# A change to a kernel

A Trainium2 kernel in raw Bass. Each change is traced through the code before it is run; then its result is given, and at the end why.

## The inputs

From the reference program:

~~~python
kernel_name = 'mk_decoder_preln_d1_seqx_r4_fae1e5'
~~~

The reference program's inputs, by name, type and shape:

~~~text
x: float32 [2, 1024, 256]
ctx_768: float32 [2, 154, 192]
L0_attn_Wq: float32 [256, 256]
L0_attn_bq: float32 [256]
L0_attn_Wk: float32 [256, 256]
L0_attn_bk: float32 [256]
L0_attn_Wv: float32 [256, 256]
L0_attn_bv: float32 [256]
L0_attn_Wo: float32 [256, 256]
L0_attn_bo: float32 [256]
L0_xattn_w_q: float32 [256, 1024]
L0_xattn_w_k: float32 [192, 1024]
L0_xattn_w_v: float32 [192, 1024]
L0_xattn_w_o: float32 [1024, 256]
L0_xattn_b_o: float32 [256]
L0_ffn_w_router: float32 [16, 256]
L0_ffn_gate_up_proj: float32 [16, 256, 1024]
L0_ffn_down_proj: float32 [16, 512, 256]
L0_ffn_w_gate: float32 [512, 256]
L0_ffn_w_up: float32 [512, 256]
L0_ffn_w_down: float32 [256, 512]
~~~

## The kernel

This version passes the check below. Parts that the changes do not touch are left out, as marked.

~~~python
from contextlib import ExitStack
import numpy as np
import concourse.bass as bass
from concourse import mybir
F32 = mybir.dt.float32
BF16 = mybir.dt.bfloat16
F32R = mybir.dt.float32r
U32 = mybir.dt.uint32
I32 = mybir.dt.int32
ALU = mybir.AluOpType
ACT = mybir.ActivationFunctionType
AX = mybir.AxisListType
P = 128
B, S, C = 2, 1024, 256
CB = 4
CT = CB * P
NCH = B * S // CT
FC = C // P
NBLK = B * S // P
EPS = 1e-5
NEG = -1.0e30
H, HD = 16, 16
GH = 4
NG = B * H // GH
VW = 32
SELF_SCALE = HD ** -0.5
Q_PART = (0, 0, 0, 1, 1, 2)
K_PART = (0, 1, 2, 0, 1, 0)
NPROD = len(Q_PART)
RUNS = ((0, 3), (3, 2), (5, 1))
KROWS = NPROD * HD
KROWS_M = KROWS + 3
QB = S // P
STEPS = [(qc, kb) for qc in range(S // CT) for kb in [*range(qc * CB, (qc + 1) * CB), *range(qc * CB)]]
NST = len(STEPS)
UNITS = [(h, qb) for h in range(GH) for qb in (0,1,2,3,4,5,6,7)]
NU = len(UNITS)
UNITS_AT = {2: 4, 3: 4, 4: 4, 5: 4, 6: 4, 7: 4, 8: 4, 9: 4}
UNIT_STEPS = list(UNITS_AT)
assert sum(UNITS_AT.values()) == NU
SPLIT_STEP = UNIT_STEPS[-1] + 1
TURN_STEP = (CB + 1, 1)
TURNS = NU + 3
P_SLOTS, S_SLOTS = 8, 3
XH, XD = 16, 64
SK, CD = 154, 192
CK = CD // 2
PAIRS = XH // 2
PK = 2 * SK
KC = 103
NKC = 3
XI = XH * XD
XSCALE = XD ** -0.5
XU = PAIRS * CB
T_LAG, PV_LAG = 3, 5
E, F = 16, 512
FF = F // P
WS = 4
NT = B * S // P + E - 1
NTT = NT + NT % 2
assert NT % 2 == 1 and NT % WS == WS - 1
def bcast_rows(v):
    return v.rearrange("(o n) -> o n", o=1).to_broadcast((P, v.shape[0]))
def build(nc, x, ctxT, wq, bq, wk, bk, wv, bv, wo, bo, wqx, wkx, wvx, wox, box, wr, wgu, wdn, wsg, wsu, wsd, out):
    parts_d = nc.dram_tensor("qk_parts", (3, 2, B, C, S), BF16, kind="Internal").ap()
    vx_d = nc.dram_tensor("cross_values", (B, SK, XI), F32, kind="Internal").ap()
    xg_d = nc.dram_tensor("expert_rows_in", (NT * P, C), F32, kind="Internal").ap()
    yg_d = nc.dram_tensor("expert_rows_out", (NT * P, C), F32, kind="Internal").ap()
    with ExitStack() as ctx:
        def sb(name, shape, dt=F32, where=ctx):
            return where.enter_context(nc.sbuf_tensor(name, shape, dt))
        def sem(name):
            return ctx.enter_context(nc.semaphore(name))
        x_all = sb("x_all", [P, NBLK, C])
        ident = sb("ident", [P, P])
# ... lines 76 to 78 left out
        before = sb("before", [P, P], BF16)
# ... lines 80 to 137 left out
                wsd_h, wsd_l = sb("wsd_h", [P, FF, C], F32R, late), sb("wsd_l", [P, FF, C], F32R, late)
                wr_hl = sb("wr_hl", [P, FC, 2 * E], F32R, late)
        with ExitStack() as moe:
            sgl = sb("sgl", [P, 2, CT], F32, moe)
            prod = sb("prod", [P, 2, CT], F32, moe)
            shT_h = sb("shT_h", [P, FF, CT], F32R, moe)
            shT_l = sb("shT_l", [P, FF, CT], F32R, moe)
            xnT_h = sb("xnT_h", [P, FC, B * S], F32R, moe)
            xnT_l = sb("xnT_l", [P, FC, B * S], F32R, moe)
            lgT = sb("lgT", [2 * E, B * S], F32, moe)
            lg_all = sb("lg_all", [P, NBLK, E], F32, moe)
            mx = sb("mx", [P, NBLK], F32, moe)
            emx = sb("emx", [P, NBLK], F32, moe)
# ... lines 151 to 160 left out
            ends = sb("ends", [P, E], F32, moe)
# ... lines 162 to 166 left out
            eotf = sb("eotf", [1, NTT], F32, moe)
            eot = sb("eot", [1, NTT], I32, moe)
            used = sb("used", [1, NTT], F32, moe)
            usedn = sb("usedn", [1, 2], F32, moe)
            filled = sb("filled", [1, 2], I32, moe)
            act_s = [sb(f"act{s}", [P, FF, P], F32, moe) for s in range(2)]
            hT = [sb(f"hT{s}", [P, FF, P], F32, moe) for s in range(2)]
            yo = [sb(f"yo{s}", [P, C], F32, moe) for s in range(2)]
            xgT = [sb(f"xgT{s}", [P, FC, P], F32, moe) for s in range(2)]
            xg = [sb(f"xg{s}", [P, C], F32, moe) for s in range(WS)]
            wgu_s = [sb(f"wgu{s}", [P, FC, 2 * F], F32, moe) for s in range(WS)]
            wdn_s = [sb(f"wdn{s}", [P, FF, C], F32, moe) for s in range(WS)]
        ps = ctx.enter_context(nc.psum_tensor("ps", [P, 8, 512], F32))
        passed_wait = {e: sem(f"passed_{e}") for e in ("dve", "pool", "pe")}
        def wait_apart(eng, name, which, value):
            eng.wait_ge(which, value)
            eng.sem_inc(passed_wait[name], 1)
        class Use:
            def __init__(self, n, slot):
                self.n, self.slot = n, slot
        def use_before(j):
            return Use(j, j % 2)
        def units_of(k):
            first = sum(n for kk, n in UNITS_AT.items() if kk < k)
            return range(first, first + UNITS_AT[k])
        def use_of(g, s, what, u=0, last=False):
            before_out = units_of(TURN_STEP[0])[-1] + 1
            j = {"unit": u + (u >= before_out), "out0": before_out, "max": NU + 1, "out1": NU + 2}[what]
            if last:
                j = {"out0": 0, "out1": 1}[what]
            return Use(g * TURNS + (NU + 1 + j), (NU + 1 + s * TURNS + j) % 2)
        MT_ALL = NU + 1 + (NG - 1) * TURNS + 2 + 2
        class Chain:
            def __init__(self, eng, name):
                self.eng, self.sem, self.base, self.n = eng, sem(name), 0, 0
            def add(self, ins):
                ins.then_inc(self.sem, 1)
                self.n += 1
            def wait(self):
                self.eng.wait_ge(self.sem, self.base + self.n)
            def wait_apart(self, name):
                wait_apart(self.eng, name, self.sem, self.base + self.n)
            def turn(self, i, per):
                self.start, self.per = self.base + self.n, per
                self.base, self.n = i * per + self.start, 0
            def turned(self, turns):
                assert self.n == self.per, (self.n, self.per)
                self.base, self.n = self.start + turns * self.per, 0
# ... lines 215 to 245 left out
        wox_done, x2_ready, xn3_ready, lg_ready = sem("wox_done"), sem("x2_ready"), sem("xn3_ready"), sem("lg_ready")
        mxl_ready, exp_ready, oh_ready, rank_ready, tno_ready = sem("mxl_ready"), sem("exp_ready"), sem("oh_ready"), sem("rank_ready"), sem("tno_ready")
        xs_ready, pos_ready, eot_ready, scattered = sem("xs_ready"), sem("pos_ready"), sem("eot_ready"), sem("scattered")
        gs_ready, us_ready, gs_silu, hs_ready, us_taken, ds_ready, ds_taken = (sem(n) for n in ("gs_ready", "us_ready", "gs_silu", "hs_ready", "us_taken", "ds_ready", "ds_taken"))
        w_in = [sem(f"w_in{s}") for s in range(WS)]
        xg_in = [sem(f"xg_in{s}") for s in range(WS)]
        te_ready, xgT_ready, ge_ready, ue_ready, silu_ready, he_ready, de_ready, yo_ready = (sem(n) for n in ("te_ready", "xgT_ready", "ge_ready", "ue_ready", "silu_ready", "he_ready", "de_ready", "yo_ready"))
        yo_out = [sem(f"yo_out{s}") for s in range(2)]
        gathered = [sem(f"gathered{n}") for n in range(4)]
        filled_ready = sem("filled_ready")
        out_ready, stored = sem("out_ready"), sem("stored")
        block = ctx.enter_context(nc.Block())
        @block.sync
        def _(sp):
            def rows(w):
                return w.rearrange("(t p) n -> p t n", p=P)
            def load_context_and_weights():
# ... lines 263 to 268 left out
                for n, b_ in enumerate((bq, bk)):
                    sp.dma_start(bqk[:, 2 * n:2 * n + 2], b_.rearrange("(t p) -> p t", p=P), allow_slow_non_contiguous=True).then_inc(in_qkv, 16)
                sp.dma_start(bv_s[:], bcast_rows(bv)).then_inc(in_qkv, 16)
                sp.dma_start(bo_s[:], bcast_rows(bo)).then_inc(in_rest, 16)
# ... lines 273 to 276 left out
                for t in range(NT):
                    sp.dma_start(xg_d[t * P:(t + 1) * P, :], zeros[:]).then_inc(zero_rows, 16)
                for t in range(E, NT):
                    sp.dma_start(yg_d[t * P:(t + 1) * P, :], zeros[:]).then_inc(zero_rows, 16)
            def store_parts(b, cc):
                c = b * 2 + cc
                for j, (ready, done) in enumerate(((hi_ready, hi_out), (mid_ready, mid_out), (lo_ready, lo_out))):
                    for qk in range(2):
                        dst = parts_d[j, qk, bass.ds(b, 1), :, bass.ds(cc * CT, CT)].rearrange("o (m p) t -> p (o m) t", p=P)
                        if qk == 0:
                            sp.wait_ge(ready, c + 1)
                        sp.dma_start(dst, qp[:, j, 2 * qk:2 * qk + 2, :]).then_inc(done, 16)
            def load_stacks(g, s):
                for part, st, qk in ((Q_PART, qst, 0), (K_PART, kst, 1)):
                    for j, n in RUNS:
                        if qk == 0:
                            src = parts_d[part[j]:part[j] + 1, qk].to_broadcast((n, B, C, S))
                        else:
                            src = parts_d[part[j]:part[j] + n, qk]
                        src = src.rearrange("a b (g d h) t -> a (b g) d (h t)", h=GH, d=HD)[:, bass.ds(g, 1)]
                        sp.dma_start(st[s][HD * j:HD * (j + n), :, :].rearrange("p h t -> p (h t)"),
                                     src.rearrange("a o d n -> a (o d) n")).then_inc(q_in[s], 16)
            def load_shift(g, s):
                sp.wait_ge(shift_ready, g + 1)
                for j in range(3):
                    sp.dma_start(qst[s][KROWS + j:KROWS + j + 1, :, :].rearrange("o h (b q) -> o (h b) q", q=P),
                                 nmp[:, j, :]).then_inc(shift_in[s], 16)
# ... lines 304 to 313 left out
            for done in (hi_out, mid_out, lo_out):
                sp.wait_ge(done, 32 * (NCH // 2 + 2))
            load_stacks(0, 0)
            store_parts(1, 1)
            load_stacks(1, 1)
            for done in (hi_out, mid_out, lo_out):
                sp.wait_ge(done, 32 * (NCH + 1))
            load_shift(0, 0)
            load_shift(1, 1)
# ... lines 323 to 335 left out
            with sp.Fori(0, B) as b:
# ... lines 337 to 339 left out
                for rows_, c, h, k0 in (((0, KC), 0, 0, 0), ((0, SK - KC), 1, 0, KC), ((SK - KC, KC), 1, 1, 0),
                                        ((0, SK - r), 2, 1, r)):
                    n = rows_[1] - rows_[0]
                    sp.dma_start(vx[rows_[0]:rows_[1], :, c, XD * h:XD * h + XD], src[k0:k0 + n, :, h, :]).then_inc(vx_in, 16)
                del r
            sp.wait_ge(eot_ready, 1)
            sp.wait_ge(scattered, 16 * NBLK)
            def load_tile(t, s):
                e = sp.value_load(eot[0:1, bass.ds(t, 1)], min_val=0, max_val=E - 1)
                row = sp.snap(t)
                sp.dma_start(xg[s][:], xg_d.rearrange("(t p) c -> t p c", p=P)[bass.ds(row, 1)].rearrange("o p c -> (o p) c")).then_inc(xg_in[s], 16)
                sp.dma_start(wgu_s[s][:], wgu[bass.ds(e, 1)].rearrange("o (t p) n -> p (o t) n", p=P)).then_inc(w_in[s], 16)
                sp.dma_start(wdn_s[s][:], wdn[bass.ds(e, 1)].rearrange("o (t p) n -> p (o t) n", p=P)).then_inc(w_in[s], 16)
            for s in range(WS):
                if s == WS - 1:
                    sp.wait_ge(ds_taken, NCH + 1)
                load_tile(s, s)
            with sp.Fori(1, NT // WS) as i:
                for s in range(WS):
                    sp.wait_ge(de_ready, i * WS + (s + 1 - WS))
                    load_tile(i * WS + s, s)
            for t in range(NT // WS * WS, NT):
                sp.wait_ge(de_ready, t + 1 - WS)
                load_tile(t, t % WS)
            for n in range(4):
                sp.wait_ge(out_ready, n + 1)
                sp.dma_start(out.rearrange("b (k p) c -> p (b k) c", p=P)[:, 4 * n:4 * n + 4, :], x_all[:, 4 * n:4 * n + 4, :]).then_inc(stored, 16)
            sp.wait_ge(stored, 64)
            for s in range(2):
                sp.wait_ge(yo_out[s], 16 * ((NT + 1 - s) // 2 + 1))
        @block.gpsimd
        def _(pool):
            chain = Chain(pool, "pool_chain")
            def do(ins):
                chain.add(ins)
                chain.wait()
            def tri(t, op, fill, base=0):
                return pool.affine_select(out=t[:], in_=t[:], compare_op=op, fill=fill, base=base,
                                          pattern=[[-1, P]], channel_multiplier=1)
            def powers(ready, done, turn):
                wait_apart(pool, "pool", ready, turn + 1)
                do(pool.tensor_scalar(vpe[:], mv[:, :, 1], EPS, None, ALU.add))
                pool.tensor_tensor(rstd[:], vpe[:], mhalf[:], ALU.pow).then_inc(done, 1)
            do(pool.memset(zeros[:], 0.0))
            pool.sem_inc(ready_zero, 1)
# ... lines 385 to 417 left out
            def copy_values(g, s):
                src = v_all[:].rearrange("p b g k n -> p (b g) k n")[:, bass.ds(g, 1)].rearrange("p o k (h d) -> p (o k) h d", h=GH)
                pool.tensor_copy(vp[s][:, :, :, 0:HD], src).then_inc(vp_ready[s], 1)
# ... lines 421 to 478 left out
        def _(act):
# ... lines 480 to 502 left out
            def exps(g, k):
                qc, kb = STEPS[k]
                n = (qc + 1) * CT - max(qc * CT, kb * P)
                act.wait_ge(pv_done, g * NST + (k + 1))
                for h in range(GH):
                    v = k * GH + h
                    act.wait_ge(s_ready, g * (NST * GH) + (v + 1))
                    act.activation(probs[:, v % P_SLOTS, 0:n], ps[:, 4 + v % S_SLOTS, 0:n], ACT.Exp, scale=SELF_SCALE).then_inc(p_ready, 1)
# ... lines 511 to 513 left out
            def copy_output(g, qc):
                act.wait_ge(pv_done, g * NST + ((CB, NST)[qc] + 2))
                act.copy(osb[:, qc, :], ps[:, 7, :]).then_inc(o_copied, 1)
            def steps_from_2(g):
                for k in range(2, NST):
                    exps(g, k)
                    if k == CB:
                        copy_output(g, 0)
# ... lines 522 to 540 left out
            with act.Fori(0, NCH) as c:
# ... lines 542 to 544 left out
                for u in range(XU + PV_LAG + 2):
# ... lines 546 to 561 left out
                    if w % CB == CB - 1 and w > 0 and w // CB % 2 == 0 and w // CB < PAIRS:
                        act.wait_ge(ox_ready, c * PAIRS + (w // CB + 1))
                        act.copy(qT[:, w // CB, :], ps[:, 2, :]).then_inc(ox_act, 1)
            def copy_turned(c):
                act.wait_ge(t3_ready, c + 1)
                act.copy(xnT_h[:, :, c * CT:(c + 1) * CT], ps[:, 4 + c % 2 * 2:6 + c % 2 * 2, :]).then_inc(xnT3_ready, 1)
            def silu_shared(c):
                for m in range(FF + 1):
                    if m < FF:
                        act.wait_ge(gs_ready, c * FF + (m + 1))
                        act.wait_ge(hs_ready, c * FF + (m + 1))
                        act.activation(sgl[:, m % 2, :], ps[:, (2, 6)[m % 2], :], ACT.Silu).then_inc(gs_silu, 1)
                    if m >= 1:
                        act.wait_ge(prod_ready, c * FF + m)
                        act.copy(shT_h[:, m - 1, :], prod[:, (m - 1) % 2, :]).then_inc(shh_ready, 1)
            for c in range(2):
                copy_turned(c)
# ... lines 579 to 581 left out
            for n in range(2):
                act.wait_ge(lgT_ready, 2 * n + 2)
                act.copy(lgT[:, 2 * n * CT:2 * (n + 1) * CT], ps[0:2 * E, 2 * n:2 * n + 2, :]).then_inc(lgT_taken, 1)
            silu_shared(1)
            act.wait_ge(mxl_ready, 1)
# ... lines 587 to 592 left out
            for s in range(2):
                act.sem_inc(yo_out[s], 16)
            act.wait_ge(zero_rows, 16 * (2 * NT - E))
            def put_rows(t, s, i1):
                act.wait_ge(de_ready, t + 1)
                act.wait_ge(yo_out[s], i1 * 16)
                act.copy(yo[s][:], ps[:, 6 + s, 0:C]).then_inc(yo_ready, 1)
                dst = yg_d.rearrange("(t p) c -> t p c", p=P)[bass.ds(t, 1)].rearrange("o p c -> (o p) c")
                act.wait_ge(yo_ready, t + 1)
                act.dma_start(dst, yo[s][:]).then_inc(yo_out[s], 16)
            def silu(t, s):
                act.wait_ge(ge_ready, t + 1)
                act.activation(act_s[s][:], ps[:, 2 + 2 * s, :].rearrange("p (f q) -> p f q", f=FF), ACT.Silu).then_inc(silu_ready, 1)
            silu(0, 0)
            with act.Fori(0, NT // 2) as i:
                silu(i * 2 + 1, 1)
                put_rows(i * 2, 0, i + 1)
                silu(i * 2 + 2, 0)
                put_rows(i * 2 + 1, 1, i + 1)
            put_rows(NT - 1, 0, NT // 2 + 1)
        @block.tensor
        def _(pe):
            def mm(out_, lhsT, rhs, start, stop):
                return pe.matmul(out_, lhsT, rhs, start=start, stop=stop, skip_group_check=True)
            pe.wait_ge(in_ctx, 48)
# ... lines 618 to 624 left out
            for n in range(8):
# ... lines 626 to 631 left out
                ins.then_inc(vc_ready, 1)
            def turn_rows(src, bank, done):
                for k in range(CB):
                    for f in range(FC):
                        ins = pe.transpose(ps[:, bank + f, k * P:(k + 1) * P], src(k, f), ident[:])
                ins.then_inc(done, 1)
            pe.wait_ge(ready_const, 1)
            pe.wait_ge(in_qkv, 96)
# ... lines 640 to 657 left out
            def max_unit(use, s, u):
                h, qb = UNITS[u]
                keys = (qb + 1) * P
                slot = 2 * use.slot
                pe.wait_ge(m_taken, use.n + 1)
                lhsT = qst[s][0:KROWS, h, qb * P:(qb + 1) * P]
                for k0 in range(0, keys, 512):
                    n = min(512, keys - k0)
                    mm(ps[:, slot + k0 // 512, 0:n], lhsT, kst[s][0:KROWS, h, k0:k0 + n], True, False)
                d = qb * P
                mm(ps[:, slot + d // 512, d % 512:d % 512 + P], identb[:], maskq[:], False, True).then_inc(m_ready, 1)
            def turn_max(use):
                pe.wait_ge(m_taken, use.n + 2)
                pe.transpose(ps[:, 2 * use.slot, 0:P], nmax[:], ident[:]).then_inc(m_ready, 1)
            def turn_output(use, g, qc):
                pe.wait_ge(o_copied, g * 2 + (qc + 2))
                pe.wait_ge(m_taken, use.n + 1)
                for k in range(CB):
                    ins = pe.transpose(ps[:, 2 * use.slot, k * P:(k + 1) * P], osb[:, qc, k * P:(k + 1) * P], ident[:])
                ins.then_inc(m_ready, 1)
# ... lines 678 to 691 left out
            def values(g, s, k):
                qc, kb = STEPS[k]
                q0 = max(qc * CT, kb * P)
                n = (qc + 1) * CT - q0
                if k in (0, CB):
                    pe.wait_ge(o_copied, g * 2 + (qc + 1))
                pe.wait_ge(p_ready, g * (NST * GH) + (k * GH + GH + S_SLOTS))
                for h in range(GH):
                    ins = mm(ps[VW * h:VW * h + VW, 7, q0 - qc * CT:CT], vp[s][:, kb, h, :], probs[:, (k * GH + h) % P_SLOTS, 0:n],
                             k in (0, CB), k in (CB - 1, NST - 1))
                ins.then_inc(pv_done, 1)
# ... lines 703 to 709 left out
            def first_steps(g, s, i1):
                pe.wait_ge(vp_ready[s], i1)
                pe.wait_ge(shift_in[s], i1 * 48)
                scores(g, s, 0)
# ... lines 714 to 719 left out
                        def some(h):
                            for u in units[len(units) * h // GH:len(units) * (h + 1) // GH]:
                                max_unit(use_of(g, s, "unit", u), 1 - s, u)
# ... lines 723 to 730 left out
            def turn_group(g, s, next_i1):
                steps_from_2(g, s, next_i1)
                first_steps(g + 1, 1 - s, next_i1)
                values(g, s, NST - 1)
                scores(g + 1, 1 - s, 1)
                turn_output(use_of(g, s, "out1"), g, 1)
                values(g + 1, 1 - s, 0)
# ... lines 738 to 750 left out
            def project(c):
                pe.wait_ge(yT_ready, c + 1)
                for k in range(CB):
                    for f in range(FC):
                        ins = mm(ps[:, 2 + c % 2 * 2 + k // 2, k % 2 * C:(k % 2 + 1) * C], yT[c % 2][:, f, k * P:(k + 1) * P], wo_s[:, f, :], f == 0, f == FC - 1)
                ins.then_inc(wo_done, 1)
            def turn_normed(c):
                pe.wait_ge(xn2_ready, c + 1)
                if c >= 1:
                    pe.wait_ge(xnT2_ready, c)
                turn_rows(lambda k, f: xn_all[:, c * CB + k, f * P:(f + 1) * P], 6, t2_ready)
# ... lines 762 to 818 left out
            def turn_for_moe(c):
                pe.wait_ge(xn3_ready, c + 1)
                if c >= 2:
                    pe.wait_ge(xnT3l_ready, c - 1)
                turn_rows(lambda k, f: xn_all[:, c * CB + k, f * P:(f + 1) * P], 4 + c % 2 * 2, t3_ready)
            def shared_expert(c):
                xh = xnT_h[:, :, bass.ds(c * CT, CT)]
                xl = xnT_l[:, :, bass.ds(c * CT, CT)]
                def by_parts(out_, parts, start, stop):
                    for n, (a, b_) in enumerate(parts):
                        ins = mm(out_, a, b_, start and n == 0, stop and n == 2)
                    return ins
                for m in range(FF):
                    pe.wait_ge(gs_silu, c * FF + (m + 1))
                    for f in range(FC):
                        wh, wl = wsg_h[:, f, m * P:(m + 1) * P], wsg_l[:, f, m * P:(m + 1) * P]
                        ins = by_parts(ps[:, (2, 6)[m % 2], :], ((wh, xh[:, f, :]), (wh, xl[:, f, :]), (wl, xh[:, f, :])), f == 0, f == FC - 1)
                    ins.then_inc(gs_ready, 1)
                    pe.wait_ge(us_taken, c * FF + (m + 1))
                    for f in range(FC):
                        wh, wl = wsu_h[:, f, m * P:(m + 1) * P], wsu_l[:, f, m * P:(m + 1) * P]
                        ins = by_parts(ps[:, (3, 7)[m % 2], :], ((wh, xh[:, f, :]), (wh, xl[:, f, :]), (wl, xh[:, f, :])), f == 0, f == FC - 1)
                    ins.then_inc(us_ready, 1)
                pe.wait_ge(ds_taken, c + 1)
                for m in range(FF):
                    pe.wait_ge(shl_ready, c * FF + (m + 1))
                    for k in range(CB):
                        h, l = (t[:, m, k * P:(k + 1) * P] for t in (shT_h, shT_l))
                        ins = by_parts(ps[:, 4 + k // 2, k % 2 * C:(k % 2 + 1) * C],
                                       ((h, wsd_h[:, m, :]), (h, wsd_l[:, m, :]), (l, wsd_h[:, m, :])),
                                       m == 0 and k % 2 == 0, m == FF - 1)
                ins.then_inc(ds_ready, 1)
# ... lines 851 to 854 left out
            shared_expert(0)
            pe.wait_ge(ds_taken, 2)
            for c in range(2, NCH):
                turn_for_moe(c)
# ... lines 859 to 878 left out
            ins.then_inc(rank_ready, 1)
            with pe.Fori(2, NCH) as c:
                shared_expert(c)
            def turn_tile(t, s, i1):
                pe.wait_ge(xg_in[s], i1 * 16)
                for f in range(FC):
                    ins = pe.transpose(ps[:, s % 2, f * P:(f + 1) * P], xg[s][:, f * P:(f + 1) * P], ident[:])
                ins.then_inc(te_ready, 1)
            def gate_up(t, s, i1):
                pe.wait_ge(w_in[s], i1 * 32)
                pe.wait_ge(xgT_ready, t + 1)
                for half, done in ((0, ge_ready), (1, ue_ready)):
                    for m in range(FF):
                        for f in range(FC):
                            ins = mm(ps[:, 2 + 2 * (s % 2) + half, m * P:(m + 1) * P], wgu_s[s][:, f, half * F + m * P:half * F + (m + 1) * P],
                                     xgT[s % 2][:, f, :], f == 0, f == FC - 1)
                    ins.then_inc(done, 1)
            def down(t, s):
                pe.wait_ge(he_ready, t + 1)
                for m in range(FF):
                    ins = mm(ps[:, 6 + s % 2, 0:C], hT[s % 2][:, m, :], wdn_s[s][:, m, :], m == 0, m == FF - 1)
                ins.then_inc(de_ready, 1)
            pe.wait_ge(ds_taken, NCH + 1)
            turn_tile(0, 0, 1)
            gate_up(0, 0, 1)
            turn_tile(1, 1, 1)
            def tile(t, s, i):
                gate_up(t + 1, (s + 1) % WS, i + 1 + (s + 1) // WS)
                down(t, s)
                turn_tile(t + 2, (s + 2) % WS, i + 1 + (s + 2) // WS)
            with pe.Fori(0, NT // WS) as i:
                for s in range(WS):
                    tile(i * WS + s, s, i)
            for t in range(NT // WS * WS, NT):
                if t + 1 < NT:
                    gate_up(t + 1, (t + 1) % WS, (t + 1) // WS + 1)
                down(t, t % WS)
                if t + 2 < NT:
                    turn_tile(t + 2, (t + 2) % WS, (t + 2) // WS + 1)
        @block.vector
        def _(dve):
            chain = Chain(dve, "dve_chain")
            def do(ins):
                chain.add(ins)
                chain.wait()
            def norm(block_of, out_of, var, rst, done, turn):
                for k in range(CB):
                    ins = dve.bn_stats(stats[:, k, :], block_of(k))
# ... lines 927 to 932 left out
                for k in range(CB):
                    for o in out_of(k):
                        ins = dve.tensor_scalar(o, block_of(k), mv[:, k, 0:1], rstd[:, k:k + 1], ALU.subtract, ALU.mult)
                ins.then_inc(done, 1)
            dve.sem_inc(v_taken, 1)
            dve.sem_inc(qf_free, 1)
# ... lines 939 to 977 left out
            def take_max(use, u):
                h, qb = UNITS[u]
                keys = (qb + 1) * P
                slot = 2 * use.slot
                dve.wait_ge(m_ready, use.n + 1)
                dve.tensor_reduce(nmax[:, h * QB + qb:h * QB + qb + 1], ps[:, slot:slot + 2, :].rearrange("p a n -> p (a n)")[:, 0:keys], AX.X, ALU.max,
                                  negate=True).then_inc(m_taken, 1)
            def split_max(use):
                dve.wait_ge(m_ready, use.n + 1)
                t = ps[0:NU, 2 * use.slot, 0:P]
                do(dve.tensor_copy(nmp[:, 0, :], t))
                dve.tensor_tensor(nmr[:], t, nmp[:, 0, :], ALU.subtract).then_inc(m_taken, 1)
                dve.wait_ge(m_taken, use.n + 3)
                do(dve.tensor_copy(nmp[:, 1, :], nmr[:]))
                dve.tensor_tensor(nmp[:, 2, :], nmr[:], nmp[:, 1, :], ALU.subtract).then_inc(shift_ready, 1)
            def take_output(use, i, s, qc):
                dve.wait_ge(m_ready, use.n + 1)
                o = ps[:, 2 * use.slot, :].rearrange("p (k h w) -> p k h w", k=CB, h=GH)
                do(dve.reciprocal(rsum[:, qc], o[:, :, :, HD:HD + 1]))
                dst = y_tok[:, bass.ds(i, 1), qc * CB:(qc + 1) * CB, s * GH * HD:(s + 1) * GH * HD].rearrange("p o k (h d) -> p (o k) h d", h=GH)
                dve.tensor_tensor(dst, o[:, :, :, 0:HD], rsum[:, qc].to_broadcast((P, CB, GH, HD)), ALU.mult).then_inc(m_taken, 1)
            def steps_from_2(i, s, lookahead):
                g = i * 2 + s
                for k in range(2, NST):
                    if lookahead and k in UNIT_STEPS:
                        for u in units_of(k):
                            take_max(use_of(g, s, "unit", u), u)
                    if lookahead and k == SPLIT_STEP:
                        split_max(use_of(g, s, "max"))
                    if k == TURN_STEP[0]:
                        take_output(use_of(g, s, "out0", last=not lookahead), i, s, 0)
# ... lines 1009 to 1031 left out
                def rows(k):
                    return x_all[:, bass.ds(c * CB + k, 1), :].rearrange("p o c -> p (o c)")
# ... lines 1034 to 1070 left out
            def gate_shared(c):
                for m in range(FF + 1):
                    if m < FF:
                        if m >= 2:
                            dve.wait_ge(shl_ready, c * FF + (m - 1))
                        dve.wait_ge(gs_silu, c * FF + (m + 3))
                        dve.wait_ge(us_ready, c * FF + (m + 1))
                        dve.tensor_tensor(prod[:, m % 2, :], sgl[:, m % 2, :], ps[:, (3, 7)[m % 2], :], ALU.mult).then_inc(us_taken, 1)
                        dve.wait_ge(us_taken, c * FF + (m + 3))
                        dve.sem_inc(hs_ready, 1)
                        dve.sem_inc(prod_ready, 1)
                    if m >= 1:
                        dve.wait_ge(shh_ready, c * FF + m)
                        dve.tensor_tensor(shT_l[:, m - 1, :], prod[:, (m - 1) % 2, :], shT_h[:, m - 1, :].bitcast(F32), ALU.subtract).then_inc(shl_ready, 1)
                dve.wait_ge(ds_ready, c + 1)
                xc = x_all[:, bass.ds(c * CB, CB), :]
                do(dve.tensor_tensor(xc, xc, ps[:, 4:6, :].rearrange("p a (k c) -> p (a k) c", k=2), ALU.add))
                dve.sem_inc(ds_taken, 1)
            def turned_low(c):
                dve.wait_ge(xnT3_ready, c + 1)
                dve.tensor_tensor(xnT_l[:, :, c * CT:(c + 1) * CT], ps[:, 4 + c % 2 * 2:6 + c % 2 * 2, :],
                                  xnT_h[:, :, c * CT:(c + 1) * CT].bitcast(F32), ALU.subtract).then_inc(xnT3l_ready, 1)
            turned_low(0)
            turned_low(1)
# ... lines 1095 to 1103 left out
            def per_block(t):
                return t[:].rearrange("p (k o) -> p k o", o=1).to_broadcast(shape)
            def per_expert(t):
                return t[:].rearrange("p (o e) -> p o e", o=1).to_broadcast(shape)
# ... lines 1108 to 1124 left out
                                 tno[:].rearrange("p (t o) -> p t o", o=1).to_broadcast((1, NTT, E)), ALU.is_le))
            do(dve.tensor_reduce(eotf[:], passed[:], AX.X, ALU.add))
            do(dve.tensor_scalar(eotf[:], eotf[:], float(E - 1), None, ALU.min))
            dve.tensor_copy(eot[:], eotf[:]).then_inc(eot_ready, 1)
            do(dve.tensor_tensor(base_t[:], ends[:], tiles[:], ALU.subtract))
            do(dve.tensor_scalar(base_t[:], base_t[:], float(P), None, ALU.mult))
            do(dve.tensor_tensor(cand[:], ps[:, 0, 0:NBLK * E].rearrange("p (k e) -> p k e", e=E), per_expert(base_t), ALU.add))
# ... lines 1132 to 1139 left out
                chain.turn(i, 1)
                gate_shared(i + 2)
            chain.turned(NCH - 2)
            def take_rows(t, s):
                dve.wait_ge(te_ready, t + 1)
                dve.tensor_copy(xgT[s][:], ps[:, s, 0:C].rearrange("p (f q) -> p f q", f=FC)).then_inc(xgT_ready, 1)
            def gated(t, s):
                dve.wait_ge(silu_ready, t + 1)
                dve.wait_ge(ue_ready, t + 1)
                dve.tensor_tensor(hT[s][:], act_s[s][:], ps[:, 3 + 2 * s, :].rearrange("p (f q) -> p f q", f=FF), ALU.mult).then_inc(he_ready, 1)
            take_rows(0, 0)
            gated(0, 0)
            take_rows(1, 1)
            with dve.Fori(0, NT // 2 - 1) as i:
                gated(i * 2 + 1, 1)
                take_rows(i * 2 + 2, 0)
                gated(i * 2 + 2, 0)
                take_rows(i * 2 + 3, 1)
            gated(NT - 2, 1)
            take_rows(NT - 1, 0)
            gated(NT - 1, 0)
_OUT = ("out_dram", (B, S, C))
def kernel(**inputs):
    import concourse.bacc as bacc
    from concourse.bass_utils import run_bass_kernel_spmd
    def a(name):
        return np.asarray(inputs[name])
    def by_group(w):
        return w.reshape(-1, H // GH, GH, HD).swapaxes(-1, -2).reshape(w.shape)
    arrays = {
        "x": a("x"), "ctxT": a("ctx_768").transpose(2, 0, 1).reshape(CD, B * SK),
        "wq": by_group(a("L0_attn_Wq")), "bq": by_group(a("L0_attn_bq")),
        "wk": by_group(a("L0_attn_Wk")), "bk": by_group(a("L0_attn_bk")),
        "wv": a("L0_attn_Wv"), "bv": a("L0_attn_bv"), "wo": a("L0_attn_Wo"), "bo": a("L0_attn_bo"),
        "wqx": a("L0_xattn_w_q"), "wkx": a("L0_xattn_w_k"), "wvx": a("L0_xattn_w_v"), "wox": a("L0_xattn_w_o"), "box": a("L0_xattn_b_o"),
        "wr": a("L0_ffn_w_router").T, "wgu": a("L0_ffn_gate_up_proj"), "wdn": a("L0_ffn_down_proj"),
        "wsg": a("L0_ffn_w_gate").T, "wsu": a("L0_ffn_w_up").T, "wsd": a("L0_ffn_w_down").T,
    }
    arrays = {k: np.ascontiguousarray(v) for k, v in arrays.items()}
    nc = bacc.Bacc("TRN2", target_bir_lowering=False, num_devices=1)
    aps = {k: nc.dram_tensor(k + "_dram", v.shape, mybir.dt.from_np(v.dtype), kind="ExternalInput").ap() for k, v in arrays.items()}
    out = nc.dram_tensor(_OUT[0], _OUT[1], F32, kind="ExternalOutput").ap()
    build(nc, **aps, out=out)
    r = run_bass_kernel_spmd(nc, [{k + "_dram": v for k, v in arrays.items()}], core_ids=[0])
    return np.asarray(r.results[0][_OUT[0]])
~~~

## The check

Each version is built for the chip and then run in the instruction-level simulator with its race detector on. The run must end, and the outputs must be finite and agree with the reference within bounds. A version can fail by a data race, a semaphore race, a deadlock, NaN or inf, wrong values, a read of memory that it has not written, or a refusal by the build. The simulator fills memory that was never written with NaN and refuses most reads of bytes that still belong to an earlier tile.

## Change 1, to the kernel above

~~~diff
--- before.py
+++ after.py
@@ -138,13 +138,6 @@
                 wsd_h, wsd_l = sb("wsd_h", [P, FF, C], F32R, late), sb("wsd_l", [P, FF, C], F32R, late)
                 wr_hl = sb("wr_hl", [P, FC, 2 * E], F32R, late)
         with ExitStack() as moe:
-            sgl = sb("sgl", [P, 2, CT], F32, moe)
-            prod = sb("prod", [P, 2, CT], F32, moe)
-            shT_h = sb("shT_h", [P, FF, CT], F32R, moe)
-            shT_l = sb("shT_l", [P, FF, CT], F32R, moe)
-            xnT_h = sb("xnT_h", [P, FC, B * S], F32R, moe)
-            xnT_l = sb("xnT_l", [P, FC, B * S], F32R, moe)
-            lgT = sb("lgT", [2 * E, B * S], F32, moe)
             lg_all = sb("lg_all", [P, NBLK, E], F32, moe)
             mx = sb("mx", [P, NBLK], F32, moe)
             emx = sb("emx", [P, NBLK], F32, moe)
@@ -169,15 +162,31 @@
             used = sb("used", [1, NTT], F32, moe)
             usedn = sb("usedn", [1, 2], F32, moe)
             filled = sb("filled", [1, 2], I32, moe)
-            act_s = [sb(f"act{s}", [P, FF, P], F32, moe) for s in range(2)]
-            hT = [sb(f"hT{s}", [P, FF, P], F32, moe) for s in range(2)]
-            yo = [sb(f"yo{s}", [P, C], F32, moe) for s in range(2)]
-            xgT = [sb(f"xgT{s}", [P, FC, P], F32, moe) for s in range(2)]
+            slotf = sb("slotf", [1, NTT], F32, moe)
+            slot = sb("slot", [1, NTT], I32, moe)
+            freed = sb("freed", [1, E], I32, moe)
             xg = [sb(f"xg{s}", [P, C], F32, moe) for s in range(WS)]
-            wgu_s = [sb(f"wgu{s}", [P, FC, 2 * F], F32, moe) for s in range(WS)]
-            wdn_s = [sb(f"wdn{s}", [P, FF, C], F32, moe) for s in range(WS)]
+            wgu_s = sb("wgu", [P, WS, FC, 2 * F], F32, moe)
+            wdn_s = sb("wdn", [P, WS, FF, C], F32, moe)
+            with ExitStack() as shared:
+                xnT_h = sb("xnT_h", [P, FC, B * S], F32R, shared)
+                xnT_l = sb("xnT_l", [P, FC, B * S], F32R, shared)
+                sgl = sb("sgl", [P, 2, CT], F32, shared)
+                prod = sb("prod", [P, 2, CT], F32, shared)
+                shT_h = sb("shT_h", [P, FF, CT], F32R, shared)
+                shT_l = sb("shT_l", [P, FF, CT], F32R, shared)
+                lgT = sb("lgT", [2 * E, B * S], F32, shared)
+            with ExitStack() as tile_bufs:
+                wgu_h = [sb(f"wgu_h{s}", [P, FC, 2 * F], F32R, tile_bufs) for s in range(2)]
+                wgu_l = [sb(f"wgu_l{s}", [P, FC, 2 * F], F32R, tile_bufs) for s in range(2)]
+                xgT_h = [sb(f"xgT_h{s}", [P, FC, P], F32R, tile_bufs) for s in range(2)]
+                xgT_l = [sb(f"xgT_l{s}", [P, FC, P], F32R, tile_bufs) for s in range(2)]
+                act_s = [sb(f"act{s}", [P, F], F32, tile_bufs) for s in range(2)]
+                h_tok = [sb(f"h{s}", [P, F], F32, tile_bufs) for s in range(2)]
+                hT = [sb(f"hT{s}", [P, FF, P], F32, tile_bufs) for s in range(2)]
+                yo = [sb(f"yo{s}", [P, C], F32, tile_bufs) for s in range(2)]
         ps = ctx.enter_context(nc.psum_tensor("ps", [P, 8, 512], F32))
-        passed_wait = {e: sem(f"passed_{e}") for e in ("dve", "pool", "pe")}
+        passed_wait = {e: sem(f"passed_{e}") for e in ("dve", "pool", "pe", "act", "sp")}
         def wait_apart(eng, name, which, value):
             eng.wait_ge(which, value)
             eng.sem_inc(passed_wait[name], 1)
@@ -249,11 +258,19 @@
         gs_ready, us_ready, gs_silu, hs_ready, us_taken, ds_ready, ds_taken = (sem(n) for n in ("gs_ready", "us_ready", "gs_silu", "hs_ready", "us_taken", "ds_ready", "ds_taken"))
         w_in = [sem(f"w_in{s}") for s in range(WS)]
         xg_in = [sem(f"xg_in{s}") for s in range(WS)]
-        te_ready, xgT_ready, ge_ready, ue_ready, silu_ready, he_ready, de_ready, yo_ready = (sem(n) for n in ("te_ready", "xgT_ready", "ge_ready", "ue_ready", "silu_ready", "he_ready", "de_ready", "yo_ready"))
+        w_here = sem("w_here")
+        wh_ready, wl_ready = sem("wh_ready"), sem("wl_ready")
+        te_ready, xh_ready, xl_ready, ge_ready, ue_ready = (sem(n) for n in ("te_ready", "xh_ready", "xl_ready", "ge_ready", "ue_ready"))
+        silu_ready, he_ready, th_ready, hT_ready, de_ready, yo_ready = (sem(n) for n in ("silu_ready", "he_ready", "th_ready", "hT_ready", "de_ready", "yo_ready"))
         yo_out = [sem(f"yo_out{s}") for s in range(2)]
         gathered = [sem(f"gathered{n}") for n in range(4)]
         filled_ready = sem("filled_ready")
         out_ready, stored = sem("out_ready"), sem("stored")
+        def ahead(i, s, d):
+            return i * WS + (s + d), (s + d) % WS, i + (s + d) // WS, i * (WS // 2) + (s + d) // 2
+        def load_rows(eng, t, slot_):
+            src = xg_d.rearrange("(t p) c -> t p c", p=P)[bass.ds(t, 1)].rearrange("o p c -> (o p) c")
+            eng.dma_start(xg[slot_][:], src).then_inc(xg_in[slot_], 16)
         block = ctx.enter_context(nc.Block())
         @block.sync
         def _(sp):
@@ -342,25 +359,28 @@
                     n = rows_[1] - rows_[0]
                     sp.dma_start(vx[rows_[0]:rows_[1], :, c, XD * h:XD * h + XD], src[k0:k0 + n, :, h, :]).then_inc(vx_in, 16)
                 del r
+            def load_expert(e, s):
+                sp.dma_start(wgu_s[:, s], wgu[bass.ds(e, 1)].rearrange("o (t p) n -> p (o t) n", p=P)).then_inc(w_in[s], 16)
+                sp.dma_start(wdn_s[:, s], wdn[bass.ds(e, 1)].rearrange("o (t p) n -> p (o t) n", p=P)).then_inc(w_in[s], 16)
+            sp.wait_ge(wox_done, NCH)
+            for s in range(WS):
+                load_expert(s, s)
             sp.wait_ge(eot_ready, 1)
             sp.wait_ge(scattered, 16 * NBLK)
-            def load_tile(t, s):
-                e = sp.value_load(eot[0:1, bass.ds(t, 1)], min_val=0, max_val=E - 1)
-                row = sp.snap(t)
-                sp.dma_start(xg[s][:], xg_d.rearrange("(t p) c -> t p c", p=P)[bass.ds(row, 1)].rearrange("o p c -> (o p) c")).then_inc(xg_in[s], 16)
-                sp.dma_start(wgu_s[s][:], wgu[bass.ds(e, 1)].rearrange("o (t p) n -> p (o t) n", p=P)).then_inc(w_in[s], 16)
-                sp.dma_start(wdn_s[s][:], wdn[bass.ds(e, 1)].rearrange("o (t p) n -> p (o t) n", p=P)).then_inc(w_in[s], 16)
-            for s in range(WS):
-                if s == WS - 1:
-                    sp.wait_ge(ds_taken, NCH + 1)
-                load_tile(s, s)
-            with sp.Fori(1, NT // WS) as i:
+            for t in range(WS):
+                load_rows(sp, t, t)
+            for s in range(WS - 1):
+                sp.wait_ge(w_in[s], 32)
+                sp.sem_inc(w_here, 1)
+            with sp.Fori(1, E // WS) as i:
                 for s in range(WS):
-                    sp.wait_ge(de_ready, i * WS + (s + 1 - WS))
-                    load_tile(i * WS + s, s)
-            for t in range(NT // WS * WS, NT):
-                sp.wait_ge(de_ready, t + 1 - WS)
-                load_tile(t, t % WS)
+                    wait_apart(sp, "sp", w_in[(s - 1) % WS], (i + (s + WS - 1) // WS) * 32)
+                    sp.sem_inc(w_here, 1)
+                    done = sp.value_load(freed[0:1, bass.ds(i * WS + (s - WS), 1)], min_val=1, max_val=NT + 1)
+                    wait_apart(sp, "sp", de_ready, done)
+                    load_expert(i * WS + s, s)
+            sp.wait_ge(w_in[WS - 1], 32 * (E // WS))
+            sp.sem_inc(w_here, 1)
             for n in range(4):
                 sp.wait_ge(out_ready, n + 1)
                 sp.dma_start(out.rearrange("b (k p) c -> p (b k) c", p=P)[:, 4 * n:4 * n + 4, :], x_all[:, 4 * n:4 * n + 4, :]).then_inc(stored, 16)
@@ -593,23 +613,63 @@
             for s in range(2):
                 act.sem_inc(yo_out[s], 16)
             act.wait_ge(zero_rows, 16 * (2 * NT - E))
-            def put_rows(t, s, i1):
-                act.wait_ge(de_ready, t + 1)
-                act.wait_ge(yo_out[s], i1 * 16)
-                act.copy(yo[s][:], ps[:, 6 + s, 0:C]).then_inc(yo_ready, 1)
+            def part_high(i, s, d):
+                t, _, _, _ = ahead(i, s, d)
+                p = (s + d) % 2
+                e1 = act.value_load(eot[0:1, bass.ds(t, 1)], min_val=0, max_val=E - 1)
+                at = act.value_load(slot[0:1, bass.ds(t, 1)], min_val=0, max_val=WS - 1)
+                wait_apart(act, "act", w_here, e1 + 1)
+                if not (isinstance(t, int) and t < 2):
+                    act.wait_ge(ue_ready, t - 1)
+                act.copy(wgu_h[p][:], wgu_s[:, bass.ds(at, 1)].rearrange("p o f n -> p (o f) n")).then_inc(wh_ready, 1)
+            def rows_high(i, s, d):
+                t, _, _, _ = ahead(i, s, d)
+                act.wait_ge(te_ready, t + 1)
+                act.copy(xgT_h[(s + d) % 2][:], ps[:, 0, 0:C].rearrange("p (f q) -> p f q", f=FC)).then_inc(xh_ready, 1)
+            def silu(i, s, d):
+                t, _, _, _ = ahead(i, s, d)
+                p = (s + d) % 2
+                act.wait_ge(ge_ready, t + 1)
+                act.activation(act_s[p][:], ps[:, 2 + 2 * p, :], ACT.Silu).then_inc(silu_ready, 1)
+            def take_turned(i, s):
+                t, _, _, _ = ahead(i, s, 0)
+                act.wait_ge(th_ready, t + 1)
+                act.copy(hT[s % 2][:], ps[:, 1, :].rearrange("p (f q) -> p f q", f=FF)).then_inc(hT_ready, 1)
+            def put_rows(i, s, d):
+                t, _, _, used_before = ahead(i, s, d)
+                p = (s + d) % 2
+                act.wait_ge(de_ready, t + 2)
+                act.wait_ge(yo_out[p], (used_before + 1) * 16)
+                act.copy(yo[p][:], ps[:, 6 + p, 0:C]).then_inc(yo_ready, 1)
                 dst = yg_d.rearrange("(t p) c -> t p c", p=P)[bass.ds(t, 1)].rearrange("o p c -> (o p) c")
                 act.wait_ge(yo_ready, t + 1)
-                act.dma_start(dst, yo[s][:]).then_inc(yo_out[s], 16)
-            def silu(t, s):
-                act.wait_ge(ge_ready, t + 1)
-                act.activation(act_s[s][:], ps[:, 2 + 2 * s, :].rearrange("p (f q) -> p f q", f=FF), ACT.Silu).then_inc(silu_ready, 1)
-            silu(0, 0)
-            with act.Fori(0, NT // 2) as i:
-                silu(i * 2 + 1, 1)
-                put_rows(i * 2, 0, i + 1)
-                silu(i * 2 + 2, 0)
-                put_rows(i * 2 + 1, 1, i + 1)
-            put_rows(NT - 1, 0, NT // 2 + 1)
+                act.dma_start(dst, yo[p][:]).then_inc(yo_out[p], 16)
+            act.wait_ge(ds_taken, NCH + 1)
+            act.wait_ge(eot_ready, 1)
+            part_high(0, 0, 0)
+            rows_high(0, 0, 0)
+            part_high(0, 0, 1)
+            silu(0, 0, 0)
+            rows_high(0, 0, 1)
+            part_high(0, 0, 2)
+            def act_tile(i, s, left=NT):
+                take_turned(i, s)
+                if left > 1:
+                    silu(i, s, 1)
+                if left > 2:
+                    rows_high(i, s, 2)
+                if left > 3:
+                    part_high(i, s, 3)
+                put_rows(i, s, 0)
+                if left > WS:
+                    t, slot_, _, _ = ahead(i, s, WS)
+                    act.wait_ge(te_ready, t + (1 - WS))
+                    load_rows(act, t, slot_)
+            with act.Fori(0, NT // WS - 1) as i:
+                for s in range(WS):
+                    act_tile(i, s)
+            for t in range((NT // WS - 1) * WS, NT):
+                act_tile(t // WS, t % WS, left=NT - t)
         @block.tensor
         def _(pe):
             def mm(out_, lhsT, rhs, start, stop):
@@ -879,42 +939,56 @@
             ins.then_inc(rank_ready, 1)
             with pe.Fori(2, NCH) as c:
                 shared_expert(c)
-            def turn_tile(t, s, i1):
-                pe.wait_ge(xg_in[s], i1 * 16)
+            def turn_tile(i, s, d):
+                _, slot_, before_, _ = ahead(i, s, d)
+                pe.wait_ge(xg_in[slot_], before_ * 16 + 16)
                 for f in range(FC):
-                    ins = pe.transpose(ps[:, s % 2, f * P:(f + 1) * P], xg[s][:, f * P:(f + 1) * P], ident[:])
+                    ins = pe.transpose(ps[:, 0, f * P:(f + 1) * P], xg[slot_][:, f * P:(f + 1) * P], ident[:])
                 ins.then_inc(te_ready, 1)
-            def gate_up(t, s, i1):
-                pe.wait_ge(w_in[s], i1 * 32)
-                pe.wait_ge(xgT_ready, t + 1)
+            def gate_up(i, s, d):
+                t, _, _, _ = ahead(i, s, d)
+                p = (s + d) % 2
+                pe.wait_ge(wl_ready, t + 1)
+                pe.wait_ge(xl_ready, t + 1)
                 for half, done in ((0, ge_ready), (1, ue_ready)):
-                    for m in range(FF):
-                        for f in range(FC):
-                            ins = mm(ps[:, 2 + 2 * (s % 2) + half, m * P:(m + 1) * P], wgu_s[s][:, f, half * F + m * P:half * F + (m + 1) * P],
-                                     xgT[s % 2][:, f, :], f == 0, f == FC - 1)
+                    cols = slice(half * F, (half + 1) * F)
+                    for f in range(FC):
+                        xh, xl, wh, wl = xgT_h[p][:, f, :], xgT_l[p][:, f, :], wgu_h[p][:, f, cols], wgu_l[p][:, f, cols]
+                        for n, (a, b_) in enumerate(((xh, wh), (xh, wl), (xl, wh))):
+                            ins = mm(ps[:, 2 + 2 * p + half, :], a, b_, f == 0 and n == 0, f == FC - 1 and n == 2)
                     ins.then_inc(done, 1)
-            def down(t, s):
+            def turn_hidden(i, s):
+                t, _, _, _ = ahead(i, s, 0)
                 pe.wait_ge(he_ready, t + 1)
                 for m in range(FF):
-                    ins = mm(ps[:, 6 + s % 2, 0:C], hT[s % 2][:, m, :], wdn_s[s][:, m, :], m == 0, m == FF - 1)
+                    ins = pe.transpose(ps[:, 1, m * P:(m + 1) * P], h_tok[s % 2][:, m * P:(m + 1) * P], ident[:])
+                ins.then_inc(th_ready, 1)
+            def down(i, s):
+                t, _, _, _ = ahead(i, s, 0)
+                at = pe.value_load(slot[0:1, bass.ds(t, 1)], min_val=0, max_val=WS - 1)
+                pe.wait_ge(hT_ready, t + 1)
+                for m in range(FF):
+                    w = wdn_s[:, bass.ds(at, 1), m, :].rearrange("p o c -> p (o c)")
+                    ins = mm(ps[:, 6 + s % 2, 0:C], hT[s % 2][:, m, :], w, m == 0, m == FF - 1)
                 ins.then_inc(de_ready, 1)
+            pe.sem_inc(de_ready, 1)
             pe.wait_ge(ds_taken, NCH + 1)
+            pe.wait_ge(eot_ready, 1)
+            turn_tile(0, 0, 0)
+            gate_up(0, 0, 0)
             turn_tile(0, 0, 1)
-            gate_up(0, 0, 1)
-            turn_tile(1, 1, 1)
-            def tile(t, s, i):
-                gate_up(t + 1, (s + 1) % WS, i + 1 + (s + 1) // WS)
-                down(t, s)
-                turn_tile(t + 2, (s + 2) % WS, i + 1 + (s + 2) // WS)
-            with pe.Fori(0, NT // WS) as i:
+            def tile(i, s, left=NT):
+                turn_hidden(i, s)
+                if left > 1:
+                    gate_up(i, s, 1)
+                if left > 2:
+                    turn_tile(i, s, 2)
+                down(i, s)
+            with pe.Fori(0, NT // WS - 1) as i:
                 for s in range(WS):
-                    tile(i * WS + s, s, i)
-            for t in range(NT // WS * WS, NT):
-                if t + 1 < NT:
-                    gate_up(t + 1, (t + 1) % WS, (t + 1) // WS + 1)
-                down(t, t % WS)
-                if t + 2 < NT:
-                    turn_tile(t + 2, (t + 2) % WS, (t + 2) // WS + 1)
+                    tile(i, s)
+            for t in range((NT // WS - 1) * WS, NT):
+                tile(t // WS, t % WS, left=NT - t)
         @block.vector
         def _(dve):
             chain = Chain(dve, "dve_chain")
@@ -1125,7 +1199,13 @@
                                  tno[:].rearrange("p (t o) -> p t o", o=1).to_broadcast((1, NTT, E)), ALU.is_le))
             do(dve.tensor_reduce(eotf[:], passed[:], AX.X, ALU.add))
             do(dve.tensor_scalar(eotf[:], eotf[:], float(E - 1), None, ALU.min))
-            dve.tensor_copy(eot[:], eotf[:]).then_inc(eot_ready, 1)
+            do(dve.tensor_copy(eot[:], eotf[:]))
+            do(dve.tensor_copy(slotf[:], eotf[:]))
+            for n in range(WS, E, WS):
+                do(dve.tensor_scalar(used[:], eotf[:], float(n), float(WS), ALU.is_ge, ALU.mult))
+                do(dve.tensor_tensor(slotf[:], slotf[:], used[:], ALU.subtract))
+            do(dve.tensor_copy(slot[:], slotf[:]))
+            dve.tensor_scalar(freed[:], ends[0:1, :], 1.0, None, ALU.add).then_inc(eot_ready, 1)
             do(dve.tensor_tensor(base_t[:], ends[:], tiles[:], ALU.subtract))
             do(dve.tensor_scalar(base_t[:], base_t[:], float(P), None, ALU.mult))
             do(dve.tensor_tensor(cand[:], ps[:, 0, 0:NBLK * E].rearrange("p (k e) -> p k e", e=E), per_expert(base_t), ALU.add))
@@ -1140,24 +1220,43 @@
                 chain.turn(i, 1)
                 gate_shared(i + 2)
             chain.turned(NCH - 2)
-            def take_rows(t, s):
-                dve.wait_ge(te_ready, t + 1)
-                dve.tensor_copy(xgT[s][:], ps[:, s, 0:C].rearrange("p (f q) -> p f q", f=FC)).then_inc(xgT_ready, 1)
-            def gated(t, s):
+            def part_low(i, s, d):
+                t, _, _, _ = ahead(i, s, d)
+                p = (s + d) % 2
+                at = dve.value_load(slot[0:1, bass.ds(t, 1)], min_val=0, max_val=WS - 1)
+                wait_apart(dve, "dve", wh_ready, t + 1)
+                dve.tensor_tensor(wgu_l[p][:], wgu_s[:, bass.ds(at, 1)].rearrange("p o f n -> p (o f) n"), wgu_h[p][:].bitcast(F32),
+                                  ALU.subtract).then_inc(wl_ready, 1)
+            def rows_low(i, s, d):
+                t, _, _, _ = ahead(i, s, d)
+                p = (s + d) % 2
+                dve.wait_ge(xh_ready, t + 1)
+                dve.tensor_tensor(xgT_l[p][:], ps[:, 0, 0:C].rearrange("p (f q) -> p f q", f=FC), xgT_h[p][:].bitcast(F32),
+                                  ALU.subtract).then_inc(xl_ready, 1)
+            def gated(i, s, d):
+                t, _, _, _ = ahead(i, s, d)
+                p = (s + d) % 2
                 dve.wait_ge(silu_ready, t + 1)
                 dve.wait_ge(ue_ready, t + 1)
-                dve.tensor_tensor(hT[s][:], act_s[s][:], ps[:, 3 + 2 * s, :].rearrange("p (f q) -> p f q", f=FF), ALU.mult).then_inc(he_ready, 1)
-            take_rows(0, 0)
-            gated(0, 0)
-            take_rows(1, 1)
-            with dve.Fori(0, NT // 2 - 1) as i:
-                gated(i * 2 + 1, 1)
-                take_rows(i * 2 + 2, 0)
-                gated(i * 2 + 2, 0)
-                take_rows(i * 2 + 3, 1)
-            gated(NT - 2, 1)
-            take_rows(NT - 1, 0)
-            gated(NT - 1, 0)
+                dve.tensor_tensor(h_tok[p][:], act_s[p][:], ps[:, 3 + 2 * p, :], ALU.mult).then_inc(he_ready, 1)
+            part_low(0, 0, 0)
+            rows_low(0, 0, 0)
+            part_low(0, 0, 1)
+            gated(0, 0, 0)
+            rows_low(0, 0, 1)
+            part_low(0, 0, 2)
+            def dve_tile(i, s, left=NT):
+                if left > 1:
+                    gated(i, s, 1)
+                if left > 2:
+                    rows_low(i, s, 2)
+                if left > 3:
+                    part_low(i, s, 3)
+            with dve.Fori(0, NT // WS - 1) as i:
+                for s in range(WS):
+                    dve_tile(i, s)
+            for t in range((NT // WS - 1) * WS, NT):
+                dve_tile(t // WS, t % WS, left=NT - t)
 _OUT = ("out_dram", (B, S, C))
 def kernel(**inputs):
     import concourse.bacc as bacc
~~~

### Trace

1. Hunks in order.
 - Buffers: the moe arrays are reordered. `wgu_s`, `wdn_s` become single arrays with a slot dimension. `slotf`, `slot`, `freed` are new. `shared` (xnT, sgl, prod, shT, lgT) and `tile_bufs` (wgu_h/l, xgT_h/l, act, h, hT, yo) are opened one after the other, so they share bytes.
 - Semaphores: `w_here`, `wh_ready`, `wl_ready`, `xh_ready`, `xl_ready`, `th_ready`, `hT_ready`, and passed_act, passed_sp; `xgT_ready` goes. Helpers `ahead`, `load_rows` are new.
 - SP: weights are loaded per expert, the first four after `wox_done`.
 - ACT: weight and row high parts, silu, hidden copy, put_rows, row loads from tile 4 on.
 - PE: turn_tile in bank 0, gate_up in banks 2 to 5 token-major, turn_hidden in bank 1, down in banks 6 and 7.
 - DVE: slot and freed tables, low parts, gated.

2. Space. Old large arrays in KiB: 64 (sgl to lgT) + 12 (act, hT, yo, xgT) + 4 + 32 + 16 = 128. New: 4 + 32 + 16 = 52, then max(64, 2·8+2·8+2+2+4+4+4+2 = 50) = 116. The new small tables are under 1 KiB, so the peak of these arrays falls by about 12 KiB. The old wait of slot 3 on `ds_taken` has gone; the old top at 128 KiB no longer exists, and the new top of `shared` at about 116 is below the old slot-2 `wdn` end at 124, which was written without that wait.

3. Are the first four weight loads too early for what lay in those bytes? `sp.wait_ge(wox_done, NCH)` means that the last cross-attention projection has completed. The arrays of earlier phases and their last readers (lines 80 to 137) are left out, so whether some short-lived constant there outlives the projection cannot be decided. This stays a residual risk, without a visible fault.

4. `tile_bufs` over `shared`. ACT does `act.wait_ge(ds_taken, NCH + 1)` before its first `part_high`. `ds_taken` starts at 1 and DVE adds one per chunk after `ds_ready` and the chained residual add, so PE has finished with xnT and shT and DVE with prod and sgl. DVE's writes come later in its own program, and follow `wh_ready`. Closed.

5. Weight counting. Before the loop SP waits 32 on slots 0, 1, 2: w_here = 3. i=1, s=0: waits `w_in[3]` at (1+3//4)·32 = 32, w_here = 4, reads freed[0], loads expert 4 into slot 0. i=1, s=1: `w_in[0]` at (1+1)·32 = 64, w_here = 5. i=3, s=3: `w_in[2]` at (3+6//4)·32 = 128, w_here = 15, loads expert 15. Last: `w_in[3]` at 128, w_here = 16. Tile of expert e waits e+1. Each wait asks for the full count of two DMAs, with no later DMA on that semaphore in flight. Closed.

6. Freeing. `freed` = ends + 1; `base_t = ends - tiles` shows ends as a running inclusive sum. PE starts `de_ready` at 1, so value ends[e]+1 means that all tiles through expert e had their down product. That follows gate_up, which waited `wl_ready`, which follows ACT's read. All readers of `wgu_s` and `wdn_s` in that slot are thus done. Filler tiles use expert 15 in slot 3, which is never replaced.

7. Slot table: e minus 4 for each of n = 4, 8, 12 not above e; e=7 gives 3, e=15 gives 3. Every step is under `do`, and `freed` increments `eot_ready` last. ACT, PE and SP wait it before `value_load`. `used` serves as scratch; its other uses are in left-out lines, so an earlier value being lost cannot be excluded, though nothing printed reads it.

8. Can ACT block itself? `act_tile(t)` runs `part_high(t+3)`, which waits for expert e(t+3). Its load waits for ends[e(t+3)-4] tiles. That would need down(t+1), behind ACT's own `take_turned(t+1)`, only if e(t+3) - e(t+1) is 4 or more, which takes a run of experts without tokens. With 2048 rows over 16 experts and each used expert holding a tile, the difference is at most 2. If it only needs down(t), PE has `hT_ready` from `take_turned(t)` issued before. Closed for ordinary routing, not for a heavily skewed one.

9. Prologue order. ACT: part 0, rows 0, part 1, silu 0, rows 1, part 2. DVE: the low parts in the same order. PE: turn 0, gate_up 0, turn 1, turn_hidden 0, gate_up 1, turn 2, down 0. part_high(2) needs `ue_ready` 1, from gate_up 0, which needs only wl and xl 1. No cycle. Tile 0: take_turned 0, silu 1, rows 2, part 3 (`ue_ready` 2), put_rows 0 (`de_ready` 2): each source is issued earlier on PE.

10. PSUM.
 - Bank 0: turn_tile(t+2) follows gate_up(t+1), which waited `xl_ready` t+2, so both readers of tile t+1 have finished; DVE reads only after `xh_ready`, so ACT and DVE do not meet.
 - Bank 1: turn_hidden(t) follows down(t-1), which waited `hT_ready` t.
 - Banks 2 to 5: gate_up(t+1) follows `he_ready` t+1, hence gated and silu of t-1; silu reads the gate bank while PE writes the other.
 - Banks 6, 7: down(t) waits `hT_ready` t+1, issued on ACT after put_rows(t-2) and its own `yo_ready` wait. Closed.

11. SBUF pairs.
 - `wgu_h`: part_high(t) waits `ue_ready` t-1, so gate_up(t-2) has read both parts.
 - `xgT_h`: rows_high(t+2) waits `te_ready` t+3, after gate_up(t+1) on PE, whose matmuls complete in order.
 - `act_s`: silu(t+1) follows `th_ready` t+1, after gated(t).
 - `h_tok`: gated(t+1) waits `ue_ready` t+2, after turn_hidden(t).
 - `hT`: take_turned(t) comes after put_rows(t-2), which waited `de_ready` t.
 - `yo`: tile t waits (t//2+1)·16.
 - `xg`: the reload of t+4 waits `te_ready` t+1.

12. Loop ends. Six trips cover tiles 0 to 23; the tail is 24 to 30 with left 7 to 1. Row loads at left 7, 6, 5 bring 28, 29, 30. part_high stops at 30, gate_up at 30. SP's closing waits on `yo_out` of 17·16 and 16·16 equal 1+16 and 1+15 increments.

13. Shapes and values. Gate: stationary xh [128,128], moving wh [128,512], output one bank; three products omit only low times low, as shared_expert does. The hidden is transposed by 128 columns, then down contracts F with `wdn_s`. Both factors are F32R written by ACT and DVE. GpSimd touches no PSUM here. Dynamic slices are in free dimensions.

14. Weighing: all printed waits close. The riskiest new access is the reload of a weight slot, closed by `wait_apart(sp, "sp", de_ready, done)`; what remains are the unseen early buffers under the first loads, `used`, and skewed routing. The forecast is a pass.

Verdict before the run: it passes the check (chance of passing: 73 in 100).

### Result

The version passed the check.

## Why change 1 passed

A near version deadlocked:

~~~text
DeadlockException: Deadlock detected!
simulate(): machine quiescent with 5 timeline(s) still parked — deadlock:
  Core 0: PE waits for ACT, ACT waits for SP, SP waits for PE.
  The program has branches, so an instruction said to be still to come may never run.
  Core 0: PE is stuck at I-7967 (FusedRegOps, just before kernel.py:676): hT_ready (Sem223) is 6 and must be >= 7. ACT I-1809 (TensorCopy, kernel.py:637) adds 1 on each pass of its loop, and ACT is stuck in that loop at I-1910; 10 more instructions would add to it.
[cut]
~~~

From that version to this one:

~~~diff
--- before.py
+++ after.py
@@ -370,16 +370,16 @@
             for t in range(WS):
                 load_rows(sp, t, t)
-            sp.wait_ge(w_in[0], 32)
-            sp.sem_inc(w_here, 1)
+            for s in range(WS - 1):
+                sp.wait_ge(w_in[s], 32)
+                sp.sem_inc(w_here, 1)
             with sp.Fori(1, E // WS) as i:
                 for s in range(WS):
-                    wait_apart(sp, "sp", w_in[(s + 1) % WS], (i + (s + 1) // WS) * 32)
+                    wait_apart(sp, "sp", w_in[(s - 1) % WS], (i + (s + WS - 1) // WS) * 32)
                     sp.sem_inc(w_here, 1)
                     done = sp.value_load(freed[0:1, bass.ds(i * WS + (s - WS), 1)], min_val=1, max_val=NT + 1)
                     wait_apart(sp, "sp", de_ready, done)
                     load_expert(i * WS + s, s)
-            for s in range(1, WS):
-                sp.wait_ge(w_in[s], 32 * (E // WS))
-                sp.sem_inc(w_here, 1)
+            sp.wait_ge(w_in[WS - 1], 32 * (E // WS))
+            sp.sem_inc(w_here, 1)
             for n in range(4):
                 sp.wait_ge(out_ready, n + 1)
~~~

The easiest place to break is `wait_apart(act, "act", w_here, e1 + 1)` in `part_high(t+3)`. ACT issues it before `take_turned(t+1)`, while SP's announcements are interleaved with its waits for freed slots. ACT must therefore never need an announcement that SP withholds until tile t+1 is done.

In this version SP announces experts 0, 1 and 2 before its loop. Each step `s` of a trip then waits `w_in[(s - 1) % WS]`, the load just issued, so from expert 4 on, expert e is announced once `freed[e-4]` has been met. Blocking needs e(t+3) - e(t+1) of 4 or more.

The near version announced only expert 0 first and waited `w_in[(s + 1) % WS]`. Expert 2 came after the wait on `freed[0]`, and up to expert 13, expert e after `freed[e-2]`. A difference of 2, three tiles in a row with consecutive experts, is then enough.

The message fits. PE is in `down` of tile 6, with `hT_ready` 6 of 7. ACT likely stands in `part_high` of tile 8 on `w_here`, and SP on `de_ready`. The expert numbers are not printed. The rule comes from the code's in-order programs; the message shows the cycle PE, ACT, SP.

On a chip. No chip run of this version is shown, and a pass in the simulator leaves that open.

The trace in hindsight. The forecast was right. Step 8 decided it: it found the circular wait through `w_here`, and its threshold of 4 is the margin that the near version lacked, with 2.

Step 8 is false in "which takes a run of experts without tokens": tiles of experts 0, 2 and 4 differ by 4 with only 1 and 3 empty, so two separate empty experts suffice. Its "the difference is at most 2" likewise holds if every expert has tokens, and can fail when one in between has none. That skewed case was not run. Step 13's "Both factors are F32R", placed after the sentence on `down`, holds for gate and up only: `hT` and `wdn_s` are F32, and `wdn_s` is loaded by DMA.

The counts in steps 2, 5 and 12 recompute as stated. Step 3 and the `used` remark in step 7 rested on left-out lines; the pass settles both for the simulator's run only. Step 4's "`ds_taken` starts at 1" also rests on an unprinted increment, though the printed `pe.wait_ge(ds_taken, c + 1)` agrees with it.

To carry over. When a loader announces arrivals in the same in-order program in which it waits for slots to be freed, work out which free precedes each announcement, and check that no consumer looking ahead needs that announcement before it can let the free happen.
